# A change to a kernel

A Trainium2 kernel in raw Bass. Each change is traced through the code before it is run; then its result is given, and at the end why.

## The inputs

From the reference program:

~~~python
kernel_name = 'mk_cond_seq_d2_seqx_r2_dc1fb7'
~~~

The reference program's inputs, by name, type and shape:

~~~text
x: float32 [8, 512, 512]
condB_vol: float32 [8]
itok_B_34_63: int32 [8]
fside_Bx16xSxS_0: float32 [8, 16, 512, 512]
mask_Bx1xSxS_bk0: bool [8, 1, 512, 512]
L0_cond_w1: float32 [512, 2048]
L0_cond_b1: float32 [2048]
L0_cond_w2: float32 [2048, 512]
L0_cond_b2: float32 [512]
L0_cond_pd_w: float32 [512, 4]
L0_cond_pd_b: float32 [4]
L0_cond_vqc_w: float32 [2, 4, 3]
L0_cond_pu_w: float32 [4, 512]
L0_cond_pu_b: float32 [512]
L0_cond_q_scale: float32 [1]
L0_cond_ln_g: float32 [512]
L0_cond_ln_b: float32 [512]
L1_cond_W_ada: float32 [512, 1024]
L1_cond_b_ada: float32 [1024]
L1_cond_Wq: float32 [512, 512]
L1_cond_bq: float32 [512]
L1_cond_Wk: float32 [512, 512]
L1_cond_bk: float32 [512]
L1_cond_Wv: float32 [512, 512]
L1_cond_bv: float32 [512]
L1_cond_Wo: float32 [512, 512]
L1_cond_bo: float32 [512]
L1_cond_W1: float32 [512, 2048]
L1_cond_b1: float32 [2048]
L1_cond_W2: float32 [2048, 512]
L1_cond_b2: float32 [512]
L1_cond_g2: float32 [512]
L1_cond_beta2: float32 [512]
~~~

## The kernel

This version passes the check below. Parts that the changes do not touch are left out, as marked.

~~~python
from contextlib import ExitStack
import numpy as np
import concourse.bass as bass
from concourse import mybir
F32 = mybir.dt.float32
F32R = mybir.dt.float32r
BF16 = mybir.dt.bfloat16
U8 = mybir.dt.uint8
I32 = mybir.dt.int32
ALU = mybir.AluOpType
ACT = mybir.ActivationFunctionType
AX = mybir.AxisListType
P = 128
B, S, D, F, H = 8, 512, 512, 2048, 16
HD = D // H
KT = D // P
TT = S // P
FT = F // P
WIRES, LAYERS = 4, 2
DIM = 2 ** WIRES
# ... lines 21 to 38 left out
def wait_apart(eng, passed, *waits):
    for sem, value in waits:
        eng.wait_ge(sem, value)
    eng.sem_inc(passed, 1)
class Chain:
    def __init__(self, eng, sem):
        self.eng, self.sem, self.base, self.n = eng, sem, 0, 0
    def at(self, base):
        self.base, self.n = base, 0
    def step(self, ins):
        self.n += 1
        ins.then_inc(self.sem, 1)
    def wait(self):
        self.eng.wait_ge(self.sem, self.base + self.n)
    def __call__(self, ins):
        self.step(ins)
        self.wait()
class Setup:
    LOADS = 11
    def __init__(self, nc, ctx, take, keep, t, consts, scratch, banks, w_pass, ada_row, ampt, prob):
        sb = lambda n, s, d=F32: take(f"su_{n}", s, d)
        sem = lambda n: ctx.enter_context(nc.semaphore(f"su_{n}"))
        NV = LAYERS * WIRES * DIM + 4
# ... lines 62 to 69 left out
        self.vw = sb("vw", [DIM, LAYERS * WIRES * 3])
        self.vcoef, self.vprod = sb("vcoef", [DIM, 2, LAYERS * WIRES * 3]), sb("vprod", [DIM, 2, LAYERS * WIRES * 3])
# ... lines 72 to 75 left out
        self.zs = sb("zs", [2 * DIM + WIRES, 3, 2 * DIM])[2 * DIM:, :, :]
        self.s_in, self.ident_in, self.wada_in, self.bada_in, self.chain, self.reduced, self.sines, self.sigmoid, \
            self.silu, self.gates_set, self.circuit_mm, self.circuit_set, self.ada_mm, self.ada_rows, self.stored = map(sem, (
                "in", "ident_in", "wada_in", "bada_in", "chain", "reduced", "sines", "sigmoid",
                "silu", "gates_set", "circuit_mm", "circuit_set", "ada_mm", "ada_rows", "stored"))
    def load_ident(self, sp):
        sp.dma_start(self.keep.ident[:, :], self.consts["ident"]).then_inc(self.ident_in, 16)
    def load(self, sp):
        t, c = self.t, self.consts
        loads = [
            (self.freq[:, :], c["freqs"]), (self.voff[:, :], c["voff"]), (self.vcoef[:, :, :], c["vcoef"]),
            *((self.zs[:, i, :], c["zsign"]) for i in range(3)),
            (self.steps_i[:, :], t["itok_B_34_63"].partition_broadcast(P)),
            (self.vol[:, :], t["condB_vol"].partition_broadcast(P)),
            (self.qs[:, :], t["L0_cond_q_scale"].partition_broadcast(P)),
            (self.vw[:, :], t["L0_cond_vqc_w"].rearrange("l w a -> (l w a)").partition_broadcast(DIM)),
# ... lines 92 to 96 left out
        sp.dma_start(self.ada.rearrange("p a n -> p (a n)"), t["L1_cond_b_ada"].partition_broadcast(B)).then_inc(self.bada_in, 16)
    def load_wada(self, sp, half):
        if half == 1:
            sp.wait_ge(self.ada_mm, 1)
        src = self.t["L1_cond_W_ada"].rearrange("(k p) n -> p k n", p=P)[:, :, half * D:(half + 1) * D]
# ... lines 102 to 106 left out
    def reduce_angle(self, link, ang, off, turns):
        nc = self.nc
        link(nc.vector.tensor_tensor(turns, ang, off, ALU.add))
        link(nc.vector.tensor_scalar(turns, turns, INV_2PI, None, ALU.mult))
        link(nc.vector.tensor_scalar(turns, turns, ROUND, None, ALU.add))
        link(nc.vector.tensor_scalar(turns, turns, ROUND, None, ALU.subtract))
        for c in (C1, C2, C3):
            link(nc.vector.scalar_tensor_tensor(ang, turns, -c, ang, ALU.mult, ALU.add))
        link(nc.vector.tensor_tensor(ang, ang, off, ALU.add))
        return nc.vector.tensor_scalar(ang, ang, PI_BELOW, -PI_BELOW, ALU.min, ALU.max)
    def choices(self, dve, link):
# ... lines 118 to 120 left out
        link(nc.vector.tensor_scalar(keep.take_f[:, :], keep.take_q[:, :], -1.0, 1.0, ALU.mult, ALU.add))
        link(nc.vector.scalar_tensor_tensor(self.qs[:, :], self.qs[:, :], -1.0, self.qs[:, :], ALU.mult, ALU.max))
        link(nc.vector.tensor_scalar(keep.q_factor[:, :], keep.take_q[:, :], self.qs[:, 0:1], None, ALU.mult))
    def embedding_angles(self, dve, link):
        nc = self.nc
        link(nc.vector.tensor_copy(self.steps[:, :], self.steps_i[:, :]))
        link(nc.vector.tensor_scalar(self.steps[:, :], self.steps[:, :], 4000.0 / 100.0, None, ALU.mult))
        for k in range(KT):
            link.step(nc.vector.tensor_scalar(self.ang[:, k, :], self.steps[:, :], self.freq[:, k % 2:k % 2 + 1], None, ALU.mult))
        link.step(nc.vector.memset(self.off[:, 0:2, :], 0.0))
        link(nc.vector.memset(self.off[:, 2:4, :], PI / 2))
        self.reduce_angle(link, self.ang[:, :, :], self.off[:, :, :], self.turns[:, :, :]).then_inc(self.reduced, 1)
    def circuit_phases(self, dve, link):
        nc, vang = self.nc, self.vang
        n = LAYERS * WIRES * DIM
        theta = self.vw[:, :].rearrange("p (g a) -> p g a", a=3)[:, :, 1:2].to_broadcast([DIM, LAYERS * WIRES, DIM])
        link.step(nc.vector.tensor_scalar(vang[:, 0:n].rearrange("p (g b) -> p g b", b=DIM), theta, 0.5, None, ALU.mult))
        for c in range(2):
            link(nc.vector.tensor_tensor(self.vprod[:, c, :], self.vcoef[:, c, :], self.vw[:, :], ALU.mult))
        for c in range(2):
            for d in range(2):
                link(nc.vector.tensor_reduce(vang[:, n + 2 * c + d:n + 2 * c + d + 1], self.vprod[:, c, :], AX.X, ALU.add))
        self.reduce_angle(link, vang[:, :], self.voff[:, :], self.vturn[:, :]).then_inc(self.reduced, 1)
    def gate_products(self, dve, link):
        nc = self.nc
        n = LAYERS * WIRES * DIM
        dve.wait_ge(self.sines, 2)
        g = self.vsin[:, 0:n].rearrange("p (l u v b) -> p l u v b", l=LAYERS, u=2, v=2)
        for l in range(LAYERS):
            link(nc.vector.tensor_tensor(self.pair[:, l, :, :], g[:, l, :, 0, :], g[:, l, :, 1, :], ALU.mult))
        link(nc.vector.tensor_tensor(self.gates[:, :, :], self.pair[:, :, 0, :], self.pair[:, :, 1, :], ALU.mult))
        for c in range(2):
            nc.vector.tensor_scalar(self.rot2[:, c, :], self.gates[:, 1, :], self.vsin[:, n + 1 - c:n + 2 - c], None, ALU.mult)\
                .then_inc(self.gates_set, 1)
    def embedding_silu(self, dve):
        dve.wait_ge(self.sigmoid, 1)
        self.nc.vector.tensor_tensor(self.sig[:, :, :], self.sig[:, :, :], self.sine[:, :, :], ALU.mult).then_inc(self.silu, 1)
    def circuit_out(self, dve, link):
        nc, keep, part = self.nc, self.keep, self.part
        n = LAYERS * WIRES * DIM
# ... lines 161 to 163 left out
        link.step(nc.vector.tensor_scalar(part[:, 0, :], im, sin_b, None, ALU.mult))
        link(nc.vector.tensor_scalar(part[:, 1, :], im, cos_b, None, ALU.mult))
        for i in range(3):
            for column, phase, op in ((0, cos_b, ALU.subtract), (1, sin_b, ALU.add)):
                nc.vector.scalar_tensor_tensor(keep.circuit[:, i, column * DIM:(column + 1) * DIM], re, phase, part[:, column, :],
                                               ALU.mult, op).then_inc(self.circuit_set, 1)
# ... lines 170 to 173 left out
    def ada_out(self, dve, link, half):
        nc, ada = self.nc, self.ada
        dve.wait_ge(self.bada_in, 16)
        dve.wait_ge(self.ada_mm, half + 1)
        bank = self.banks[1 - half][0:B, :]
        if half == 0:
            link(nc.vector.tensor_tensor(ada[:, 0, :], bank, ada[:, 0, :], ALU.add))
            nc.vector.tensor_scalar(ada[:, 0, :], ada[:, 0, :], 1.0, None, ALU.add).then_inc(self.ada_rows, 1)
        else:
            nc.vector.tensor_tensor(ada[:, 1, :], bank, ada[:, 1, :], ALU.add).then_inc(self.ada_rows, 1)
# ... lines 184 to 191 left out
    def circuit_products(self, pe, p_out):
        nc = self.nc
        pe.wait_ge(self.gates_set, 2)
        pe.wait_ge(p_out, 1)
# ... lines 196 to 199 left out
    def ada_product(self, pe, half):
# ... lines 201 to 205 left out
        mm.then_inc(self.ada_mm, 1)
# ... lines 207 to 213 left out
KB = 1024
class Memory:
    def __init__(self, nc):
        self.nc = nc
    def at(self, start, name, shape, dtype=F32):
        with ExitStack() as ctx:
            if start:
                ctx.enter_context(self.nc.sbuf_tensor(f"before_{name}", [P, start], U8))
            return ctx.enter_context(self.nc.sbuf_tensor(name, shape, dtype))
# ... lines 223 to 232 left out
XTH, XTL, XRES = 128 * KB, 136 * KB, 144 * KB
XIN, W_PASS, ROWS = 152 * KB, 160 * KB, 168 * KB
HIDDEN, STACK = 176 * KB, 188 * KB
ROW, PUB_ROW, PD, PT = 192 * KB, 196 * KB, 198 * KB, 200 * KB
SETUP, SMALL, COLUMNS = 202 * KB, 204 * KB, 204 * KB + 832
def ffn_stage(nc, ctx, mem, banks, small, keep, t, table, scratch, l0, out):
    L = "L0" if l0 else "L1"
# ... lines 240 to 243 left out
    at = lambda start, n, s, d=F32: mem.at(start, f"{L}_{n}", s, d)
    sem = lambda n: ctx.enter_context(nc.semaphore(f"{L}_{n}"))
    w1h, w1l = at(W1H, "w1h", [P, FT // TT, KT, TT * P], F32R), at(W1L, "w1l", [P, FT // TT, KT, TT * P], F32R)
    w2h, w2l = at(W2H, "w2h", [P, FT, D], F32R), at(W2L, "w2l", [P, FT, D], F32R)
    xin, xres, w_pass = at(XIN, "xin", [P, TT, D]), at(XRES, "xres", [P, TT, D]), at(W_PASS, "w_pass", [P, TT, D])
    xth, xtl = keep.xth, keep.xtl
    hid = [at(HIDDEN + i * 2 * KB, f"hid{i}", [P, S]) for i in range(2)]
    hh = [at(HIDDEN + (4 + i * 2) * KB, f"hh{i}", [P, S], F32R) for i in range(2)]
    hl = [at(HIDDEN + (8 + i * 2) * KB, f"hl{i}", [P, S], F32R) for i in range(2)]
    row, b2r = at(ROW, "row", [P, D]), at(ROW + 2 * KB, "b2r", [P, D])
    gain, offset = at(ROWS, "gain", [P, D]), at(ROWS + 2 * KB, "offset", [P, D])
    b1c = small("L0_b1c", [P, FT]) if l0 else at(COLUMNS, "b1c", [P, FT])
    stat, mv, power, rstd, shift = keep.stat, keep.mv, keep.power, keep.rstd, keep.shift
    turn, acc, misc = banks[0:2], banks[2:6], banks[6:8]
    consts_in, w_hi, w_lo = map(sem, ("consts_in", "w_hi", "w_lo"))
    x_in, xres_in, stored = map(sem, ("x_in", "xres_in", "stored"))
    turned, xt_hi, xt_lo = map(sem, ("turned", "xt_hi", "xt_lo"))
    h_mm, h_act, h_hi, h_lo, y_mm, y_out = map(sem, ("h_mm", "h_act", "h_hi", "h_lo", "y_mm", "y_out"))
    row_added, n_var, n_rstd, n_shift, normed = map(sem, ("row_added", "n_var", "n_rstd", "n_shift", "normed"))
    gained, affine_done, dve_chain = map(sem, ("gained", "affine_done", "dve_chain"))
    passed_dve, passed_pe = sem("passed_dve"), sem("passed_pe")
    if l0:
        pub_row = at(PUB_ROW, "pub_row", [P, D])
# ... lines 267 to 273 stand in the diff
        pdw, pdb = at(COLUMNS, "pdw", [P, KT, WIRES]), small("L0_pdb", [P, WIRES])
        angle, cos_sin = keep.angle, keep.cos_sin
        take = mem.run(SETUP, SMALL)
        pairs = take("L0_pairs", [P, 2, TT, 4])
        amp = keep.amp
        setup = Setup(nc, ctx, take, keep, t, table, scratch, misc, w_pass, ada_row, prob[0:WIRES, :], ampt)
        pd_set, p_mm, pt_out, p_turned, p_out, p_sig, halved, cs_out, amp_out, amp_turned, ampt_out, state_mm, \
            prob_hi, prob_out, up_mm, up_added, row_set, ada_in = map(sem, (
                "pd_set", "p_mm", "pt_out", "p_turned", "p_out", "p_sig", "halved", "cs_out", "amp_out", "amp_turned",
                "ampt_out", "state_mm", "prob_hi", "prob_out", "up_mm", "up_added", "row_set", "ada_in"))
    else:
        consts2_in = sem("consts2_in")
        gain0, offset0 = at(XTL, "gain0", [P, D]), at(XTL + 2 * KB, "offset0", [P, D])
        xin0 = at(W2H + 24 * KB, "xin0", [P, TT, D])
    across = lambda n: t[n].partition_broadcast(P)
    g, o = across("L0_cond_ln_g" if l0 else "L1_cond_g2"), across("L0_cond_ln_b" if l0 else "L1_cond_beta2")
    columns = (b1c[:, :], b1.rearrange("(m p) -> p m", p=P))
    wide = [(b2r[:, :], b2.partition_broadcast(P)), (gain[:, :], g), (offset[:, :], o)]
    if l0:
        urgent = [columns, (pdw[:, :, :], t["L0_cond_pd_w"].rearrange("(k p) n -> p k n", p=P))]
        consts = wide + [(pub_row[:, :], across("L0_cond_pu_b")), (pdb[:, :], across("L0_cond_pd_b"))]
# ... lines 295 to 307 left out
    w_in = [] if l0 else [sem(f"w_in{c}") for c in range(CH)]
# ... lines 309 to 311 left out
    if not l0:
        passed = [at((W2H, HIDDEN + 8 * KB, W2H + 8 * KB)[c], f"passing{c}", [P, TT, D]) for c in range(EARLY)]
        passing = passed + [(xres, w_pass)[c % 2] for c in range(EARLY, CH)]
    x_count = lambda b: (b - AHEAD) * KT
    if l0:
# ... lines 317 to 319 left out
        ring = [at((W_PASS, XRES)[i // TT] + i % TT * 2 * KB, f"ring{i}", [P, KT, P]) for i in range(2 * TT)]
        ring_in = [sem(f"ring_in{i}") for i in range(2 * TT)]
        x0_in = [sem(f"x0_in{k}") for k in range(KT)]
        urgent_in = sem("urgent_in")
# ... lines 324 to 334 left out
    def on_sync(sp):
# ... lines 336 to 343 left out
        def load_x(b):
            sp.dma_start(xin[:, :, :], rows(x_src[b])).then_inc(x_in, 16)
        def batch(b, first, last, ahead=None):
            if not last and (l0 or not first):
                sp.wait_ge(turned, x_count(b) + KT)
                load_x(b + 1)
            if l0 and last:
                ahead()
            if not first:
                store(b - 1)
                sp.wait_ge(stored, b * 16)
            else:
                sp.wait_ge(w_lo, len(pieces) if l0 else CH)
            sp.dma_start(xres[:, :, :], rows(x_src[b])).then_inc(xres_in, 16)
# ... lines 358 to 363 stand in the diff
        def start(ahead):
            def body(b, first, last):
                batch(b, first, last, ahead)
            def load_piece(n):
                sp.dma_start(piece(n)[3], piece(n)[0]).then_inc(ring_in[n % len(ring)], 16)
            setup.load_ident(sp)
            for k in range(KT):
                cut = slice(k * P, (k + 1) * P)
                sp.dma_start(xin[:, :, cut], rows(x_src[0])[:, :, cut]).then_inc(x0_in[k], 16)
                if k == 1:
                    load_piece(0)
            load_piece(1)
# ... lines 376 to 380 left out
            setup.load(sp)
# ... lines 382 to 388 left out
            setup.load_wada(sp, 0)
            each_batch(sp, body)
        def early(part):
            if part == 0:
                sp.dma_start(xin0[:, :, :], rows(x_src[0])).then_inc(x_in, 16)
# ... lines 394 to 418 left out
    def on_gpsimd(pool):
# ... lines 420 to 422 left out
        def norm_tile(buf, n, i, g, o):
            pool.wait_ge(normed, n * TT + i + 1)
            nc.gpsimd.tensor_tensor(buf[:, i, :], buf[:, i, :], g, ALU.mult).then_inc(gained, 1)
            pool.wait_ge(gained, n * TT + i + 1)
            nc.gpsimd.tensor_tensor(buf[:, i, :], buf[:, i, :], o, ALU.add).then_inc(affine_done, 1)
# ... lines 428 to 435 left out
        def body(b, first, last):
            if l0 and not first:
                tail(b - 1)
            if not l0 and not last:
                norm(xin, b + 1, gain[:, :], offset[:, :])
            pool.wait_ge(xres_in, b * 16 + 16)
            if l0:
                pool.wait_ge(row_set, b + 1)
            for i in range(TT):
                nc.gpsimd.tensor_tensor(xres[:, i, :], xres[:, i, :], (row if l0 else b2r)[:, :], ALU.add)\
                    .then_inc(row_added, 1)
# ... lines 447 to 468 left out
    def on_scalar(act):
# ... lines 470 to 485 left out
        def norm(buf, n):
            for i in range(TT):
                norm_tile(buf, n, i)
        def turn_out_of(b, k):
            act.wait_ge(turned, x_count(b) + k + 1)
            nc.scalar.activation(xth[:, k, :], turn[k % 2][:, :], ACT.Copy).then_inc(xt_hi, 1)
        def turn_out(b):
            for k in range(KT):
                turn_out_of(b, k)
        def run(beside=None):
            def body(b, first, last):
# ... lines 497 to 504 stand in the diff
                        act.wait_ge(h_lo, b * FT + m - 1)
                    if l0 and first and m == 0:
                        act.wait_ge(urgent_in, 16 * len(urgent))
                    nc.scalar.activation(hid[m % 2][:, :], turn[m % 2][:, :], func, bias=b1c[:, m:m + 1]).then_inc(h_act, 1)
                    if l0 and first and m == 1:
                        inputs()
                    if l0 and first and m < 7:
                        for n in range(4 * m + 4, 4 * m + 8):
                            round_piece(n)
                    if not l0 and first and m in SPLITS:
                        split_weights(SPLITS[m])
                    if l0 and first and m == 4:
                        setup.take_sines(act)
                    if l0 and first and m == 5:
                        setup.take_sigmoid(act)
# ... lines 520 to 523 left out
                    if l0 and m == 5:
                        act.wait_ge(p_out, b + 1)
                        nc.scalar.activation(angle[:, :, :], angle[:, :, :], ACT.Sigmoid).then_inc(p_sig, 1)
# ... lines 527 to 536 left out
                    if not l0 and not last and m == 8:
                        norm(xin, b + 1)
# ... lines 539 to 552 left out
    def on_vector(dve):
        link = Chain(dve, dve_chain)
        setup_link = Chain(dve, setup.chain) if l0 else None
        def split(c, k):
            _, hi, lo = chunks[c]
            dve.wait_ge(w_hi, KT * c + k + 1)
            ins = nc.vector.tensor_tensor(lo[:, k, :], passing[c][:, k, :], hi[:, k, :].bitcast(F32), ALU.subtract)
# ... lines 560 to 568 left out
        def norm_stats(buf, n):
            for i in range(TT):
                link.step(nc.vector.bn_stats(stat[:, i, :], buf[:, i, :]))
            wait_apart(dve, passed_dve, (dve_chain, link.base + link.n))
            for i in range(TT):
                link.step(nc.vector.bn_aggr(mv[:, i, :], stat[:, i, :]))
            link.wait()
            nc.vector.tensor_scalar(mv[:, :, 1], mv[:, :, 1], EPS, None, ALU.add).then_inc(n_var, 1)
        def norm_shift(n):
            dve.wait_ge(n_rstd, n + 1)
            nc.vector.scalar_tensor_tensor(shift[:, :], mv[:, :, 0], -1.0, rstd[:, :], ALU.mult, ALU.mult)\
# ... lines 580 to 585 left out
            for k in range(KT):
                turn_out_of(b, k)
        def circuit_row(b, first):
            if not first:
                dve.wait_ge(row_added, b * TT)
            link(nc.vector.tensor_scalar(row[:, :], b2r[:, :], keep.take_f[:, bass.ds(b, 1)], None, ALU.mult))
            nc.vector.scalar_tensor_tensor(row[:, :], pub_row[:, :], keep.q_factor[:, bass.ds(b, 1)], row[:, :],
                                           ALU.mult, ALU.add).then_inc(row_set, 1)
        def circuit_inputs(b):
            dve.wait_ge(p_turned, b + 1)
            halves = misc[1][:, 0:TT * 2 * WIRES].rearrange("p (t a w) -> p t w a", t=TT, a=2)
            link(nc.vector.tensor_reduce(angle[:, :, :], halves, AX.X, ALU.add))
# ... lines 598 to 603 stand in the diff
            nc.vector.tensor_scalar(cos_sin[:, 0, :, :], cos_sin[:, 1, :, :], -1.0, PI / 2, ALU.mult, ALU.add)\
                .then_inc(halved, 1)
        def circuit_amplitudes(b):
            dve.wait_ge(cs_out, b + 1)
            for h in range(2):
                for i in range(2):
                    one = cos_sin[:, i, :, 2 * h:2 * h + 1].to_broadcast([P, TT, 2])
                    two = cos_sin[:, :, :, 2 * h + 1].rearrange("p c t -> p t c")
                    link(nc.vector.tensor_tensor(pairs[:, h, :, 2 * i:2 * i + 2], one, two, ALU.mult))
            for i in range(4):
                ins = nc.vector.tensor_tensor(amp[:, :, 4 * i:4 * i + 4],
                                              pairs[:, 0, :, i:i + 1].to_broadcast([P, TT, 4]),
                                              pairs[:, 1, :, :], ALU.mult)
# ... lines 617 to 621 left out
        def circuit_add(b, i):
            dve.wait_ge(up_mm, b * TT + i + 1)
            dve.wait_ge(row_added, b * TT + i + 1)
            nc.vector.scalar_tensor_tensor(xres[:, i, :], misc[i % 2][:, :], keep.q_factor[:, bass.ds(b, 1)],
                                           xres[:, i, :], ALU.mult, ALU.add).then_inc(up_added, 1)
        def setup_step(m):
            if m == 1:
                setup.choices(dve, setup_link)
                setup.embedding_angles(dve, setup_link)
            if m == 2:
                setup.circuit_phases(dve, setup_link)
            if m == 5:
                setup.gate_products(dve, setup_link)
            if m == 6:
                setup.embedding_silu(dve)
                dve.wait_ge(consts_in, 16 * len(consts))
                circuit_row(0, True)
            if m == 7:
                setup.circuit_out(dve, setup_link)
            if m == 9:
                setup.ada_out(dve, setup_link, 0)
            if m == 11:
                setup.ada_out(dve, setup_link, 1)
        def run(beside=None):
            if l0:
                for k in range(KT):
                    turn_out_of(0, k)
                    if k == 1:
                        rest_of_piece(0)
                rest_of_piece(1)
                dve.wait_ge(urgent_in, 16 * len(urgent))
                link(nc.vector.memset(pd_zero[:, :, :], 0.0))
                link(nc.vector.tensor_copy(pd[:, :, :], pd_zero[:, :, :]))
                link(nc.vector.tensor_copy(pd[:, :, 0:WIRES], pdw[:, :, :]))
                nc.vector.tensor_tensor(pd[:, :, WIRES:2 * WIRES], pdw[:, :, :], pd[:, :, 0:WIRES].bitcast(F32),
                                        ALU.subtract).then_inc(pd_set, 1)
                rest_of_piece(2)
                rest_of_piece(3)
# ... lines 660 to 667 stand in the diff
                if l0 and not first:
                    circuit_row(b, first)
                for m in range(FT):
                    dve.wait_ge(h_act, b * FT + m + 1)
                    if not (first and m < 2):
                        dve.wait_ge(y_mm, b * FT + m - 1)
                    nc.vector.tensor_copy(hh[m % 2][:, :], hid[m % 2][:, :]).then_inc(h_hi, 1)
                    dve.wait_ge(h_hi, b * FT + m + 1)
                    nc.vector.tensor_tensor(hl[m % 2][:, :], hid[m % 2][:, :], hh[m % 2][:, :].bitcast(F32), ALU.subtract)\
                        .then_inc(h_lo, 1)
                    if l0 and first and m < 7:
# ... lines 679 to 682 left out
                    if l0 and first:
                        setup_step(m)
                    if l0 and not first:
                        if m == 0:
                            dve.wait_ge(y_out, b * TT)
                            norm_stats(xres, 2 * b - 2)
                        if m == 2:
                            norm_shift(2 * b - 2)
                        if m == 5:
                            dve.wait_ge(affine_done, b * 2 * TT - TT)
                            norm_stats(xres, 2 * b - 1)
# ... lines 694 to 701 stand in the diff
                            circuit_amplitudes(b)
                        if m == 11:
                            circuit_halves(b)
                        if m >= 12:
                            circuit_add(b, m - 12)
                    if not l0 and not last:
                        if m == 5:
                            dve.wait_ge(x_in, b * 16 + 32)
                            norm_stats(xin, b + 1)
                        if m == 7:
                            norm_shift(b + 1)
# ... lines 713 to 717 left out
                for i in range(TT):
                    if l0:
                        dve.wait_ge(up_added, b * TT + i + 1)
                        nc.vector.scalar_tensor_tensor(xres[:, i, :], acc[i][:, :], keep.take_f[:, bass.ds(b, 1)],
                                                       xres[:, i, :], ALU.mult, ALU.add).then_inc(y_out, 1)
                    else:
                        dve.wait_ge(row_added, b * TT + i + 1)
                        nc.vector.tensor_tensor(xres[:, i, :], acc[i][:, :], xres[:, i, :], ALU.add).then_inc(y_out, 1)
                assert link.n == links, (link.n, links)
# ... lines 727 to 733 left out
        def first_stats():
            dve.wait_ge(x_in, 16)
# ... lines 736 to 738 left out
    def on_tensor(pe):
        def turn_in(b, k, ahead, buf=xin, x_ready=None):
            if k == 0 and (ahead or not l0):
                if x_ready:
                    x_ready()
                elif l0:
                    pe.wait_ge(x_in, b * 16)
                else:
                    pe.wait_ge(affine_done, b * TT + TT)
            if ahead and k < 2:
# ... lines 749 to 751 left out
            if l0 and not ahead:
# ... lines 753 to 762 left out
            split_product(pe, turn[m % 2][:, :], [(w1h[:, c, k, cut], w1l[:, c, k, cut], xth[:, k, :], xtl[:, k, :])
                                                  for k in range(KT)]).then_inc(h_mm, 1)
        def down(b, m, first):
            if first and (l0 or m % TT == 0):
                pe.wait_ge(w_lo, ready(1, m))
            pe.wait_ge(h_lo, b * FT + m + 1)
            if m == 0 and not first:
                pe.wait_ge(y_out, b * TT)
            for i in range(TT):
                cut = slice(i * P, (i + 1) * P)
                pe.matmul(acc[i][:, :], hh[m % 2][:, cut], w2h[:, m, :], start=m == 0, stop=False)
                pe.matmul(acc[i][:, :], hl[m % 2][:, cut], w2h[:, m, :], start=False, stop=False)
# ... lines 775 to 789 stand in the diff
                mm.then_inc(amp_turned, 1)
            if m == 11:
                wait_apart(pe, passed_pe, (ampt_out, b + 1))
                pe.matmul(misc[1][0:6 * DIM, :], keep.circuit[:, :, :].rearrange("p i j -> p (i j)"), ampt,
                          start=True, stop=True)\
                    .then_inc(state_mm, 1)
            if m >= 12:
                i = m - 12
                if i == 0:
                    pe.wait_ge(prob_out, b + 1)
                if i == 0 and first:
                    pe.wait_ge(setup.ada_rows, 2)
                if i >= 2:
                    pe.wait_ge(up_added, b * TT + i - 1)
                pe.matmul(misc[i % 2][:, :], stack[:, i * P:(i + 1) * P], keep.zpu[:, :], start=True, stop=True)\
                    .then_inc(up_mm, 1)
        def setup_step(m):
            if m == 6:
                setup.circuit_products(pe, p_out)
            if m == 8:
                pe.wait_ge(setup.circuit_set, 7)
                setup.ada_product(pe, 0)
            if m == 10:
                pe.wait_ge(setup.ada_rows, 1)
            if m == 11:
                setup.ada_product(pe, 1)
        def run(beside=None, x_after=None, x_ready=None):
            def inputs():
                for k in range(KT):
                    pe.matmul(misc[0][:, :], pd[:, k, :], xth[:, k, :], start=k == 0, stop=False)
                    mm = pe.matmul(misc[0][:, :], pd[:, k, :], xtl[:, k, :], start=False, stop=k == KT - 1)
                mm.then_inc(p_mm, 1)
# ... lines 822 to 830 stand in the diff
                    pe.wait_ge(xt_lo, x_count(b) + KT)
                for m in range(FT):
                    up(b, m, first)
                    if l0 and first and m == 1:
                        pe.wait_ge(pd_set, 1)
                        inputs()
                    if not l0 and first:
                        beside(m)
                    if m >= 2:
                        down(b, m - 2, first)
                    if l0:
                        circuit(b, m, first)
# ... lines 843 to 845 left out
                    for k in (2 * half, 2 * half + 1):
                        if not last:
                            turn_in(b + 1, k, True)
                        elif l0:
                            turn_in(b + 1, k, True, x_after, x_ready)
                    down(b, FT - 2 + half, first)
            if l0:
                pe.wait_ge(setup.ident_in, 16)
                for k in range(KT):
                    turn_in(0, k, False)
            each_batch(pe, body)
        return {"run": run}
# ... lines 858 to 864 stand in the diff
    with eng.Fori(0, (B - 2) // 2) as i:
        body(i * 2 + 1, 1, False, False)
        body(i * 2 + 2, 0, False, False)
    body(B - 1, (B - 1) % 2, False, True)
def attention_stage(nc, ctx, mem, banks, small, keep, t, scratch, ffn0, ffn1):
    GROUP, BLOCKS, PHASES = 4, H // 4 * TT, H // 4
    UNITS, PHASE, SLOTS = GROUP * BLOCKS, GROUP * TT, 16
    QH, QL, KH, KL = range(4)
    KEYS = {0: (1, 1), 4: (2, 0), 5: (2, 1), 6: (3, 0), 7: (3, 1), 10: (4, 0), 11: (4, 1), 15: (5, 0)}
    OUTS = {1: (0,), 2: (1,), 3: (2, 3)}
    VALUES = {9: 0, 12: 1, 13: 2, 14: 3}
    TURNS, LAST_TURNS = {5: 0, 6: 1, 8: 3}, {9: 0, 10: 1, 11: 2, 12: 3}
# ... lines 877 to 880 left out
    at = lambda start, n, s, d=F32: mem.at(start, f"at_{n}", s, d)
    sem = lambda n: ctx.enter_context(nc.semaphore(f"at_{n}"))
    weight = {n: (at(W1H + i * 8 * KB, f"w{n}h", [P, KT, D], F32R), at(W1L + i * 8 * KB, f"w{n}l", [P, KT, D], F32R))
              for i, n in enumerate("kqvo")}
    xin0, xin8, xres = at(W2H, "xin0", [P, TT, D]), at(W2H + 24 * KB, "xin8", [P, TT, D]), at(XRES, "xres", [P, TT, D])
    xin = [at((W_PASS, XIN)[i] + 4 * KB, f"xin{i + 1}", [P, 2, D]) for i in range(2)]
    nat = [at(W2H + (8 + 8 * i) * KB, f"nat{i}", [P, 4, S], F32R) for i in range(2)]
    v = [at(W2H + 24 * KB, "v0", [P, KT, D]), at(ROWS, "v1", [P, KT, D])]
    bias = at(W2L, "bias", [P, SLOTS, S])
    xth = [keep.xth, at(W2H, "xth1", [P, KT, S], F32R)]
    xtl = [keep.xtl, at(HIDDEN + 8 * KB, "xtl1", [P, KT, S], F32R)]
    cth, ctl = at(W_PASS, "cth", [P, KT, S], F32R), at(XIN, "ctl", [P, KT, S], F32R)
    mask8, mask = at(PUB_ROW, "mask8", [P, TT, S], U8), at(ROW, "mask", [P, TT, S], BF16)
    pt = at(HIDDEN, "pt", [P, GROUP, KT, P])
    over_by, normal = at(PT, "over_by", [P, S]), at(SETUP, "normal", [P, S])
# ... lines 896 to 899 left out
    bor = at(PD, "bor", [P, D])
    turn, score, gen, ctx_ps = banks[0:2], banks[2:6], banks[6], banks[7]
    s0, s1 = ffn0["sems"], ffn1["sems"]
    consts_in, w_hi, w_lo, bq_set = map(sem, ("consts_in", "w_hi", "w_lo", "bq_set"))
    w_in = [sem(f"w_in{i}") for i in range(4)]
    x_in, xres_in, stored, mask_in, mask_set = map(sem, ("x_in", "xres_in", "stored", "mask_in", "mask_set"))
    bias_in = [[sem(f"bias_in{r}{i}") for i in range(2)] for r in range(4)]
    masked, score_mm, scored, exped, turned, pt_even, pt_odd, pv_mm = map(sem, (
        "masked", "score_mm", "scored", "exped", "turned", "pt_even", "pt_odd", "pv_mm"))
    x_mm, nat_mm, v_mm, o_mm, over_mm = map(sem, ("x_mm", "nat_mm", "v_mm", "o_mm", "over_mm"))
    xt_hi, xt_lo, nat_hi, nat_lo, v_out, o_out, over_out = map(sem, (
        "xt_hi", "xt_lo", "nat_hi", "nat_lo", "v_out", "o_out", "over_out"))
    inv_set, spread_set, normed, ct_hi, ct_lo, res_ready = map(sem, (
        "inv_set", "spread_set", "normed", "ct_hi", "ct_lo", "res_ready"))
    passed_dve, passed_sp = sem("passed_dve"), sem("passed_sp")
    columns = lambda n: t[f"L1_cond_{n}"].rearrange("(m p) -> p m", p=P)
    consts = [(bqc[:, :], columns("bq")), (bkc[:, :], columns("bk")), (bvc[:, :], columns("bv")),
              (bor[:, :], t["L1_cond_bo"].partition_broadcast(P))]
    passing = [at((XIN, W_PASS, XIN, W_PASS)[c], f"passing{c}", [P, KT, D]) for c in range(4)]
# ... lines 919 to 921 left out
    def following(b, m, last):
        if m + 1 < BLOCKS:
            return b, m + 1
        return None if last else (b + 1, 0)
    def sync(sp, f0, f1):
        def load_weights(c):
            sp.dma_start(passing[c][:, :, :], chunks[c][0]).then_inc(w_in[c], 16)
        def load_bias(b, m, i):
            tile, u = divmod(m, TT)
            h = GROUP * tile + 2 * i
            src = t["fside_Bx16xSxS_0"][b, h:h + 2, u * P:(u + 1) * P, :].rearrange("h p n -> p h n")
            sp.dma_start(bias[:, m % 4 * 4 + 2 * i:m % 4 * 4 + 2 * i + 2, :], src).then_inc(bias_in[m % 4][i], 16)
# ... lines 934 to 942 stand in the diff
            sp.dma_start(mask8[:, :, :], rows(t["mask_Bx1xSxS_bk0"][0, 0])).then_inc(mask_in, 16)
            sp.wait_ge(s0["y_mm"], (B - 1) * FT + TT)
            sp.dma_start(xin0[:, :, :], rows(scratch["x1"][0])).then_inc(x_in, 16)
            for i in range(2):
                load_bias(0, 0, i)
            sp.wait_ge(w_lo, 1)
            load_weights(2)
        f0["start"](ahead)
        for m in range(1, 4):
            sp.wait_ge(s0["y_mm"], (B - 1) * FT + TT * (m + 1))
            for i in range(2):
# ... lines 954 to 957 left out
        def body(b, odd, first, last):
            for m in range(BLOCKS):
# ... lines 960 to 967 left out
                if m == 4 and not last:
# ... lines 969 to 972 left out
                    for i in range(2):
                        sp.dma_start(xin[i][:, :, :], rows(scratch["x1"][b + 1])[:, 2 * i:2 * i + 2, :]).then_inc(x_in, 16)
# ... lines 975 to 979 left out
                if m == 9:
                    if first:
                        sp.wait_ge(s0["stored"], 16 * B)
# ... lines 983 to 1005 left out
    def gpsimd(pool, f0, f1):
        def add_mask(b, m):
            if m < TT:
                pool.wait_ge(mask_set, b * TT + m + 1)
            for j in range(GROUP):
# ... lines 1011 to 1013 left out
                nc.gpsimd.tensor_tensor(tile, tile, mask[:, m % TT, :], ALU.add).then_inc(masked, 1)
        def body(b, odd, first, last):
            for m in range(BLOCKS):
# ... lines 1017 to 1026 left out
                if m == 13:
                    pool.wait_ge(xres_in, b * 16 + 16)
                    for i in range(TT):
                        nc.gpsimd.tensor_tensor(xres[:, i, :], xres[:, i, :], bor[:, :], ALU.add).then_inc(res_ready, 1)
# ... lines 1031 to 1040 left out
    def scalar(act, f0, f1):
# ... lines 1042 to 1053 left out
        def values(b, odd, i, bank, rows_done=False):
            act.wait_ge(v_mm, b * TT + i + 1)
            if rows_done:
                act.wait_ge(s0["affine_done"], B * 2 * TT)
# ... lines 1058 to 1064 left out
        def turn_out(b, m, j, first):
# ... lines 1066 to 1068 left out
            nc.scalar.activation(pt[:, j, :, :].rearrange("p k q -> p (k q)"), turn[0][:, :], ACT.Copy).then_inc(pt_even, 1)
# ... lines 1070 to 1095 left out
        def body(b, odd, first, last):
            for m in range(BLOCKS):
# ... lines 1098 to 1115 left out
                after = following(b, m, last)
# ... lines 1117 to 1149 left out
    def vector(dve, f0, f1):
        def split(c, k):
            _, hi, lo = chunks[c]
            dve.wait_ge(w_hi, KT * c + k + 1)
            if c == 1:
                ins = nc.vector.scalar_tensor_tensor(lo[:, k, :], passing[c][:, k, :], Q_SCALE, hi[:, k, :].bitcast(F32),
                                                     ALU.mult, ALU.subtract)
            else:
                ins = nc.vector.tensor_tensor(lo[:, k, :], passing[c][:, k, :], hi[:, k, :].bitcast(F32), ALU.subtract)
            if k == KT - 1:
                ins.then_inc(w_lo, 1)
        def set_mask(b, u, first):
            if u == 0:
                dve.wait_ge(mask_in, b * 16 + 16)
            if first:
                dve.wait_ge(s0["row_added"], B * TT)
            else:
                dve.wait_ge(masked, b * UNITS - UNITS + GROUP * (BLOCKS - TT + u + 1))
            nc.vector.tensor_scalar(mask[:, u, :], mask8[:, u, :], MASKED, None, ALU.mult).then_inc(mask_set, 1)
# ... lines 1169 to 1171 left out
        def nat_lo_of(b, tile, query, bank):
            dve.wait_ge(nat_hi, nat_count(b, tile, query))
            hi, lo = (QH, QL) if query else (KH, KL)
            nc.vector.scalar_tensor_tensor(nat[tile % 2][:, lo, :], bank[:, :], (bqc if query else bkc)[:, tile:tile + 1],
                                           nat[tile % 2][:, hi, :].bitcast(F32), ALU.add, ALU.subtract).then_inc(nat_lo, 1)
        def output(b, i, bank):
            dve.wait_ge(o_mm, b * TT + i + 1)
            dve.wait_ge(res_ready, b * TT + i + 1)
            nc.vector.tensor_tensor(xres[:, i, :], bank[:, :], xres[:, i, :], ALU.add).then_inc(o_out, 1)
        def scores(b, m, j):
            n = GROUP * m + j
            slot = n % SLOTS
            wait_apart(dve, passed_dve, (masked, b * UNITS + n + 1), (score_mm, b * UNITS + n + 1))
            nc.vector.tensor_tensor_reduce(bias[:, slot, :], score[j][:, :], bias[:, slot, :], -1.0, -MASKED,
                                           ALU.add, ALU.min, neg_top[:, slot:slot + 1]).then_inc(scored, 1)
        def turn_out(b, m, j, first):
# ... lines 1188 to 1190 left out
            nc.vector.tensor_copy(pt[:, j, :, :].rearrange("p k q -> p (k q)"), turn[1][:, :]).then_inc(pt_odd, 1)
        def inverse(b, phase, alone=False):
# ... lines 1193 to 1197 left out
            nc.vector.tensor_copy(spread, inv[:, :].unsqueeze(2).to_broadcast([P, PHASE, HD])).then_inc(spread_set, 1)
        def normalize(b, phase):
            dve.wait_ge(pv_mm, b * BLOCKS + TT * phase + TT)
            dve.wait_ge(over_out, b * PHASES + phase + 1)
            nc.vector.tensor_tensor(normal[:, :], ctx_ps[:, :], over_by[:, :], ALU.mult).then_inc(normed, 1)
        def context_lo(b, phase):
            dve.wait_ge(ct_hi, b * PHASES + phase + 1)
            nc.vector.scalar_tensor_tensor(ctl[:, phase, :], normal[:, :], bvc[:, phase:phase + 1],
                                           cth[:, phase, :].bitcast(F32), ALU.add, ALU.subtract).then_inc(ct_lo, 1)
        def beside(m):
# ... lines 1208 to 1210 left out
            if m == 8:
                dve.wait_ge(consts_in, 16 * len(consts))
                nc.vector.tensor_scalar(bqc[:, :], bqc[:, :], Q_SCALE, None, ALU.mult).then_inc(bq_set, 1)
# ... lines 1214 to 1223 left out
        def body(b, odd, first, last):
            for m in range(BLOCKS):
                phase, u = divmod(m, TT)
                after = following(b, m, last)
# ... lines 1228 to 1289 left out
    def tensor(pe, f0, f1):
# ... lines 1291 to 1297 left out
        def turn_x(b, k, bank, last=False):
            if k == 0 and last:
                pe.wait_ge(s1["affine_done"], TT)
            elif k == 0:
                pe.wait_ge(x_in, b * 32 + 16)
            for i in range(TT):
                tile = xin8[:, i, :] if last else xin[i // 2][:, i % 2, :]
# ... lines 1305 to 1333 left out
        def scores(b, m, first=False):
# ... lines 1335 to 1346 left out
        def context(b, odd, m, first):
# ... lines 1348 to 1354 left out
            for k in range(KT):
                for j in range(GROUP):
                    h = GROUP * tile + j
                    mm = pe.matmul(ctx_ps[j * HD:(j + 1) * HD, u * P:(u + 1) * P], v[odd][:, k, h * HD:(h + 1) * HD],
                                   pt[:, j, k, :], start=k == 0, stop=k == KT - 1)
# ... lines 1360 to 1418 left out
        f0["run"](x_after=xin0, x_ready=lambda: pe.wait_ge(x_in, 16))
        pe.wait_ge(s0["xt_lo"], B * KT + KT)
        pe.wait_ge(s0["up_added"], B * TT)
# ... lines 1422 to 1431 left out
        pe.wait_ge(s0["y_out"], B * TT)
# ... lines 1433 to 1435 left out
        def body(b, odd, first, last):
            for m in range(BLOCKS):
                after = following(b, m, last)
# ... lines 1439 to 1467 left out
class Keep:
    def __init__(self, nc, ctx):
# ... lines 1470 to 1472 left out
        self.zpu = ctx.enter_context(nc.sbuf_tensor("zpu", [6 * DIM, D], F32R))
# ... lines 1474 to 1477 left out
    def place(self, mem, small):
        self.xth, self.xtl = mem.at(XTH, "xth", [P, KT, S], F32R), mem.at(XTL, "xtl", [P, KT, S], F32R)
# ... lines 1480 to 1482 left out
        self.angle, self.cos_sin = small("angle", [P, TT, WIRES]), small("cos_sin", [P, 2, TT, WIRES])
        self.inv = self.angle[:, :, :].rearrange("p t w -> p (t w)")
        self.neg_top = self.cos_sin[:, 0, :, :].rearrange("p t w -> p (t w)")
        self.amp = self.sums[:, :].rearrange("p (t n) -> p t n", n=DIM)
def build(nc, t, consts, out):
    scratch = {"x1": nc.dram_tensor("x1_scratch", (B, S, D), F32, kind="Internal").ap(),
               "x2": nc.dram_tensor("x2_scratch", (B, S, D), F32, kind="Internal").ap(),
               "ada": nc.dram_tensor("ada_scratch", (B, 2 * D), F32, kind="Internal").ap()}
# ... lines 1491 to 1496 left out
        first = ffn_stage(nc, ctx, mem, banks, small, keep, t, consts, scratch, True, scratch["x1"])
        last = ffn_stage(nc, ctx, mem, banks, small, keep, t, consts, scratch, False, out)
# ... lines 1499 to 1515 left out
def circuit_constants():
    bit = lambda i, w: i >> (WIRES - 1 - w) & 1
    def permuted(l):
        to = []
        for i in range(DIM):
            v = [bit(i, w) for w in range(WIRES)]
            for c in range(WIRES):
                if v[c]:
                    v[(c + l + 1) % WIRES] ^= 1
            to.append(sum(x << (WIRES - 1 - w) for w, x in enumerate(v)))
# ... lines 1526 to 1529 left out
    voff = np.zeros((DIM, LAYERS * WIRES * DIM + 4), np.float64)
    vcoef = np.zeros((DIM, 2, LAYERS * WIRES * 3), np.float64)
    for k in range(DIM):
        for w in range(WIRES):
            for i in range(DIM):
                voff[k, w * DIM + i] = entry[bit(from1[k], w), bit(i, w)]
                voff[k, (WIRES + w) * DIM + i] = entry[bit(i, w), bit(k, w)]
            vcoef[k, 0, w * 3 + 2] = 0.5 if bit(from1[k], w) else -0.5
            vcoef[k, 0, (WIRES + w) * 3] = 0.5 if bit(k, w) else -0.5
            vcoef[k, 1, w * 3] = 0.5 if bit(k, w) else -0.5
        n = LAYERS * WIRES * DIM
        ones = bin(k).count("1")
        voff[k, n:] = [0.0, np.pi / 2, -np.pi / 2 * ones, np.pi / 2 - np.pi / 2 * ones]
    sign = np.array([[1.0 - 2.0 * bit(to2[j], w) for j in range(DIM)] for w in range(WIRES)])
    return voff, vcoef, np.concatenate([sign, sign], axis=1)
def constants():
    voff, vcoef, zsign = circuit_constants()
    half = D // 2
# ... lines 1548 to 1554 left out
def kernel(**inputs):
# ... lines 1556 to 1559 left out
    for name in _INS:
        a = np.ascontiguousarray(inputs[name])
# ... lines 1562 to 1566 left out
    out = nc.dram_tensor("out", (B, S, D), F32, kind="ExternalOutput").ap()
# ... lines 1568 to 1570 left out
~~~

## The check

Each version is built for the chip and then run in the instruction-level simulator with its race detector on. The run must end, and the outputs must be finite and agree with the reference within bounds. A version can fail by a data race, a semaphore race, a deadlock, NaN or inf, wrong values, a read of memory that it has not written, or a refusal by the build. The simulator fills memory that was never written with NaN and refuses most reads of bytes that still belong to an earlier tile.

## Change 1, to the kernel above

~~~diff
--- before.py
+++ after.py
@@ -267,7 +267,9 @@
         ada_row = at(ROWS + 4 * KB, "ada_row", [P, 2, D])
         pd = at(PD, "pd", [P, KT, P], F32R)
         pd_zero = row[:, :].rearrange("p (k n) -> p k n", k=KT)
-        pt = at(PT, "pt", [2 * WIRES, S])
+        pt, unused = at(PT, "pt", [2 * WIRES, S]), at(PT, "unused", [P, S])
+        pd_across = at(W_PASS, "pd_across", [P, D, WIRES])
+        pd_in = sem("pd_in")
         amp_prob = at(STACK, "amp_prob", [4 * DIM, S])
         ampt, prob = amp_prob[0:DIM, :], amp_prob[2 * DIM:4 * DIM, :]
         stack = at(STACK + 2 * KB, "stack", [6 * DIM, S], F32R)
@@ -358,6 +360,8 @@
             if l0 and first:
                 setup.load_wada(sp, 1)
                 setup.store_rows(sp)
+                across_all = t["L0_cond_pd_w"].rearrange("d w -> (d w)").partition_broadcast(P)
+                sp.dma_start(pd_across[:, :, :].rearrange("p d w -> p (d w)"), across_all).then_inc(pd_in, 16)
             if l0:
                 sp.dma_start(ada_row[:, :, :].rearrange("p a n -> p (a n)"),
                              scratch["ada"][b].partition_broadcast(P)).then_inc(ada_in, 16)
@@ -497,8 +501,6 @@
                 def inputs():
                     act.wait_ge(p_mm, b + 1)
                     nc.scalar.activation(pt[:, :], misc[0][0:2 * WIRES, :], ACT.Copy).then_inc(pt_out, 1)
-                if l0 and not first:
-                    inputs()
                 for m in range(FT):
                     act.wait_ge(h_mm, b * FT + m + 1)
                     if not (first and m < 2):
@@ -598,6 +600,17 @@
             link(nc.vector.tensor_tensor(angle[:, :, :], angle[:, :, :],
                                          pdb[:, :].unsqueeze(1).to_broadcast([P, TT, WIRES]), ALU.add))
             nc.vector.tensor_scalar(angle[:, :, :], angle[:, :, :], 10.0, -10.0, ALU.min, ALU.max).then_inc(p_out, 1)
+        def next_inputs(b, i):
+            if i == 0:
+                wait_apart(dve, passed_dve, (x_in, b * 16), (pd_in, 16))
+            for w in range(WIRES):
+                link.step(nc.vector.tensor_tensor_reduce(unused[:, :], xin[:, i, :], pd_across[:, :, w], 1.0, 0.0, ALU.mult, ALU.add,
+                                                         angle[:, i, w:w + 1]))
+            if i == TT - 1:
+                link.wait()
+                link(nc.vector.tensor_tensor(angle[:, :, :], angle[:, :, :],
+                                             pdb[:, :].unsqueeze(1).to_broadcast([P, TT, WIRES]), ALU.add))
+                nc.vector.tensor_scalar(angle[:, :, :], angle[:, :, :], 10.0, -10.0, ALU.min, ALU.max).then_inc(p_out, 1)
         def circuit_angles(b):
             dve.wait_ge(p_sig, b + 1)
             link(nc.vector.tensor_scalar(cos_sin[:, 1, :, :], angle[:, :, :], PI, 0.5, ALU.mult, ALU.mult))
@@ -660,8 +673,10 @@
             ahead = link.n
             def body(b, first, last):
                 if l0:
-                    links = 1 + 2 + 1 + 4 + (0 if first else 4 * TT)
-                    link.at(ahead if first else ahead + 8 + (b - 1) * (8 + 4 * TT))
+                    following = 0 if last else TT * WIRES + 1
+                    links = 1 + (2 if first else 0) + 1 + 4 + (0 if first else 4 * TT) + following
+                    rest = TT * WIRES + 1
+                    link.at(ahead if first else ahead + 8 + rest + (b - 1) * (6 + 4 * TT + rest))
                 else:
                     links = 0 if last else 2 * TT
                     link.at(ahead + b * 2 * TT)
@@ -694,8 +709,10 @@
                         if m == 6:
                             norm_shift(2 * b - 1)
                     if l0:
-                        if m == 3:
+                        if m == 3 and first:
                             circuit_inputs(b)
+                        if 8 <= m < 8 + TT and not last:
+                            next_inputs(b + 1, m - 8)
                         if m == 5:
                             circuit_angles(b)
                         if m == 7:
@@ -775,15 +792,15 @@
                 mm = pe.matmul(acc[i][:, :], hh[m % 2][:, cut], w2l[:, m, :], start=False, stop=m == FT - 1)
             mm.then_inc(y_mm, 1)
         def circuit(b, m, first):
-            if m == 2:
-                if not first:
-                    pe.wait_ge(up_added, b * TT)
-                wait_apart(pe, passed_pe, (pt_out, b + 1))
+            if m == 2 and first:
+                pe.wait_ge(pt_out, 1)
                 for i in range(TT):
                     mm = pe.transpose(misc[1][:, i * 2 * WIRES:(i + 1) * 2 * WIRES], pt[:, i * P:(i + 1) * P],
                                       keep.ident[0:2 * WIRES, 0:2 * WIRES])
                 mm.then_inc(p_turned, 1)
             if m == 9:
+                if not first:
+                    pe.wait_ge(up_added, b * TT)
                 pe.wait_ge(amp_out, b * 4 + 4)
                 for i in range(TT):
                     mm = pe.transpose(misc[0][0:DIM, i * P:(i + 1) * P], amp[:, i, :], keep.ident[:, :])
@@ -822,9 +839,6 @@
             def body(b, first, last):
                 if l0:
                     pe.wait_ge(xt_lo, b * KT + KT)
-                    if not first:
-                        pe.wait_ge(up_added, b * TT)
-                        inputs()
                 elif first:
                     x_ready()
                 else:
@@ -858,7 +872,7 @@
     sems = {n: s for n, s in (("turned", turned), ("xt_lo", xt_lo), ("y_mm", y_mm), ("y_out", y_out), ("h_act", h_act),
                               ("stored", stored), ("affine_done", affine_done), ("w_lo", w_lo), ("x_in", x_in))}
     if l0:
-        sems.update(row_set=row_set, row_added=row_added, p_mm=p_mm, up_added=up_added, ada_mm=setup.ada_mm)
+        sems.update(row_set=row_set, row_added=row_added, p_out=p_out, up_added=up_added)
     return {"sync": on_sync, "gpsimd": on_gpsimd, "scalar": on_scalar, "vector": on_vector, "tensor": on_tensor, "sems": sems}
 def each_pair(eng, body):
     body(0, 0, True, False)
@@ -934,9 +948,8 @@
         def ahead():
             sp.wait_ge(s0["turned"], B * KT)
             load_weights(0)
-            sp.wait_ge(s0["ada_mm"], 2)
+            sp.wait_ge(s0["p_out"], B)
             load_weights(1)
-            sp.wait_ge(s0["p_mm"], B)
             for dst, src in consts:
                 sp.dma_start(dst, src).then_inc(consts_in, 16)
             sp.wait_ge(s0["row_set"], B)
~~~

### Trace

1. The diff, hunk by hunk.
- 267: `unused` [P,S] at PT (200 KB), `pd_across` [P,512,4] at W_PASS (160 KB), semaphore `pd_in`.
- 358 (sync): after `load_wada(sp, 1)` and `store_rows(sp)`, a DMA fills `pd_across` and raises `pd_in`.
- 497 (scalar): `inputs()` is removed for batches after the first.
- 598 (vector): new `next_inputs` reads `xin` and `pd_across`, writes `unused` and `angle`, raises `p_out`.
- 660: the `links` constants and chain bases change.
- 694: `circuit_inputs` runs in the first batch only; `next_inputs(b + 1, m - 8)` runs at m = 8..11 unless last.
- 775 (tensor): the pt transposes run in the first batch only; the `up_added` wait moves to m == 9.
- 822 (tensor): the wait and `inputs()` for later batches are removed.
- 858, 934: `p_out` replaces `p_mm` and `ada_mm` as the gate for attention's loads.

2. Sizes. `pd_across` holds 512·4·4 = 8192 bytes, 160 to 168 KB, exactly up to ROWS. `unused` holds 2048 bytes, 200 to 202 KB, exactly up to SETUP. Neither spills into its neighbour.

3. Chain counts. First batch: circuit_row 1, circuit_inputs 2, circuit_angles 1, amplitudes 4, next_inputs 16 + 1 = 17, total 25. The constant is 1+2+1+4+0+17 = 25, and the next base is ahead + 8 + 17, also 25. Middle batch: 1+1+4+16+17 = 39; the stride is 6+16+17 = 39. Last: 1+1+4+16 = 22, and the formula gives 22. The assert holds in all three.

4. Who overwrites `xin` while `next_inputs` reads it? The DMA for x of batch b+2 waits for `turned` of batch b+1. Those transposes come after PE's `down(b, 13)`, which waits `h_lo` at b·16+14. DVE reaches that increment only after m = 11, where `link.wait()` covers the reads. The next load is ordered behind the reads, and attention's `load_weights(0)` into XIN is too, through `turned` at B·KT.

5. Is the wait value for `x_in` right? Batch 0 uses `x0_in`, so load_x(1) brings `x_in` to 16. `next_inputs(1, 0)` waits for 16, and the middle case `next_inputs(4, 0)` waits for 64 after four loads. The last, batch 7, waits for 112 after seven loads. These values agree.

6. Who fills `pd_across`, and can that happen before its reader? The reader is DVE in batch 0, m = 8: `if 8 <= m < 8 + TT and not last: next_inputs(b + 1, m - 8)`, with i = 0, which performs `wait_apart(dve, passed_dve, (x_in, b * 16), (pd_in, 16))`. The only increment of `pd_in` is the sync engine's new DMA. In batch 0 the sync queue runs load_x(1), the `w_lo` wait, the `xres` load, then `setup.load_wada(sp, 1)`, then `setup.store_rows(sp)`, then that DMA.

7. Sync passes `load_wada(sp, 1)` when `ada_mm` reaches 1. PE's `setup_step(8)` gives that: it waits `circuit_set` at 7, work done by DVE at m = 7 in `circuit_out`, then runs `ada_product(pe, 0)`. DVE has done m = 7, so this part proceeds even with DVE standing at m = 8.

8. `store_rows` comes next. Its body is left out. Its name, the `ada_rows` and `stored` semaphores, and the reader `scratch["ada"][b]` show that it stores the rows of `ada` to DRAM. Those rows are completed by DVE in `ada_out`: half 0 is called at `if m == 9`, half 1 at `if m == 11`, each ending in `.then_inc(self.ada_rows, 1)`. The Trainium skill's DMA page says that a semaphore wait for a DMA happens on the issuing sequencer before dispatch. A correct store therefore makes sync itself wait for `ada_rows`, to 2 for both halves; even a wait for 1 needs DVE at m = 9.

9. Does DVE reach m = 9? Its stream is in order, and `next_inputs(1, 0)` at m = 8 stands ahead of `setup_step(9)`. With `pd_in` at 0 it does not pass. The cycle is: DVE m = 8 waits `pd_in` 16; `pd_in` needs the sync DMA; the DMA stands behind `store_rows`; `store_rows` needs `ada_rows`; `ada_rows` needs DVE m = 9 and 11. Nothing in the cycle comes from another engine.

10. Could the omitted body avoid the wait? A store issued before the rows are final would race with DVE's writes of `ada` in the passing version, so a wait there is required. The W_PASS bytes point the same way: `w_pass` is still needed by `ada_product` for half 1 at PE m = 11. A `pd_across` load issued before `ada_mm` reaches 2 would overwrite the weights. A safe fill of this address can thus never precede DVE m = 8: PE `up(0, 10)` and `up(0, 11)` rely on `hid` and `h_lo` progress that DVE supplies, and PE m = 10 waits `ada_rows` 1. The conflict holds by memory as well as by semaphore.

11. The rest of the engines. ACT stops on `h_lo` and PE on `h_lo` once DVE stands still. Pool in batch 0 waits for inputs already supplied or for later work. None of them raises `pd_in`.

12. Remaining places. `pt` and `unused` share bytes, but the only `pt` reads end before `p_turned`, which DVE waits for at m = 3. `angle` is overwritten from m = 8, after `circuit_angles` at m = 5. Its sigmoid was waited for through `p_sig`. `p_out` counts 1 from `circuit_inputs` and 7 from `next_inputs`, giving B = 8 for attention. The four reductions into `unused` have no wait between them; they rewrite scratch bytes on one engine, and they are issued only after the blocked wait.

13. Weighing. The cycle of steps 6 to 10 arises in the first batch on every schedule and precedes every new vector read. It rests on the unseen `store_rows` only so far as a store must wait for its rows. An overwrite of `w_pass` would follow only if that wait were absent. The forecast is a run that stops with DVE at m = 8 waiting for `pd_in` and sync waiting for `ada_rows`.

Verdict before the run: it deadlocks (chance of passing: 4 in 100).

### Result

The version deadlocked.

~~~text
DeadlockException: Deadlock detected!
simulate(): machine quiescent with 6 timeline(s) still parked — deadlock:
  Core 0: DVE waits for SP, SP waits for DVE.
  The program has branches, so an instruction said to be still to come may never run.
  Core 0: DVE is stuck at I-4271 (EventSemaphore, just before kernel.py:607): L0_pd_in (Sem126) is 0 and must be >= 16. SP I-143 (DMACopy, kernel.py:364) would add 16, but comes 1 instruction after I-141, where SP is stuck.
  Core 0: SP is stuck at I-141 (DMACopy, kernel.py:105): su_ada_rows (Sem140) is 0 and must be >= 2. DVE I-4285 (TensorScalarPtr, kernel.py:181) would add 1, but comes 14 instructions after I-4271, where DVE is stuck; 1 more instruction would add to it.
  Core 0: ACT is stuck at I-2028 (EventSemaphore, just before kernel.py:510): L0_h_mm (Sem110) is 11 and must be >= 12. PE I-7808 (Matmult, kernel.py:212) would add 1, but comes 12 instructions after I-7796, where PE is stuck; 36 more instructions would add to it.
  Core 0: PE is stuck at I-7796 (EventSemaphore, just before kernel.py:210): su_ada_rows (Sem140) is 0 and must be >= 1. DVE I-4285 (TensorScalarPtr, kernel.py:181) would add 1, but comes 14 instructions after I-4271, where DVE is stuck; 1 more instruction would add to it.
  Core 0: PL is stuck at I-1174 (TensorTensor, kernel.py:426): L0_n_var (Sem117) is 0 and must be >= 1. DVE I-4414 (TensorScalarPtr, kernel.py:578) would add 1, but comes 102 instructions after I-4271, where DVE is stuck; 5 more instructions would add to it.
~~~

## Trying a fix

Step 9 found it: DVE I-4271 holds `L0_pd_in` at 0 of 16 before `ada_out`, while SP I-141 wants `su_ada_rows` 2. With the fill left behind `store_rows`, the reductions in batch 0 must follow DVE's `ada_out` at m = 11; moving the fill would hit `w_pass`. The unwaited writes of `unused` from step 12 get waits too.

~~~diff
--- before.py
+++ after.py
@@ -605,6 +605,6 @@
                 wait_apart(dve, passed_dve, (x_in, b * 16), (pd_in, 16))
             for w in range(WIRES):
-                link.step(nc.vector.tensor_tensor_reduce(unused[:, :], xin[:, i, :], pd_across[:, :, w], 1.0, 0.0, ALU.mult, ALU.add,
-                                                         angle[:, i, w:w + 1]))
+                link(nc.vector.tensor_tensor_reduce(unused[:, :], xin[:, i, :], pd_across[:, :, w], 1.0, 0.0, ALU.mult, ALU.add,
+                                                    angle[:, i, w:w + 1]))
             if i == TT - 1:
                 link.wait()
@@ -712,6 +712,6 @@
                         if m == 3 and first:
                             circuit_inputs(b)
-                        if 8 <= m < 8 + TT and not last:
-                            next_inputs(b + 1, m - 8)
+                        if m >= 12 and not last:
+                            next_inputs(b + 1, m - 12)
                         if m == 5:
                             circuit_angles(b)
~~~

DVE now supplies both `ada_rows` before it waits for `pd_in` at m = 12, so sync can issue the fill. Chain counts stay 25, 39 and 22, and `p_out` still reaches B. The risk is `xin`: its last reads move to m = 15, and the next load waits for all four turns. Turns 2 and 3 likely need DVE's later `xt_lo`, through left-out lines. That order looks forced, because two banks serve four turns. Chance of passing: 80 in 100.

The patched version passed the check.

The pass bears out the move to m = 12; the patched version was not run on a chip. It is a cure, but it also moves the reductions in batches 1 to 6, where `pd_in` is already 16, giving up their place beside m = 8 to 11. No run tested the waits on `unused` alone. DVE I-4271 does not hold `L0_pd_in` at 0: it waits for it, and the fill that would raise it stands behind SP I-141. "moving the fill would hit `w_pass`" is too wide: a fill after `ada_mm` 2 would not. The order of `xt_lo` before turns 2 and 3 rests on left-out lines.

## Why change 1 failed

The rule is that a queue does not pass an unmet wait; it comes from the message and the code. The Trainium skill's DMA page adds that a DMA's semaphore wait is held on the issuing sequencer, and its hang page lists unsatisfiable waits as a cause of hangs. Before the change `circuit_inputs` in batch 0 waited for `p_turned`, raised by PE, and for nothing behind `store_rows`. A chip would hang too (not run).

The trace in hindsight. Step 9 decided it, on the queue order set out in step 6; step 8 inferred the `ada_rows` wait from left-out `store_rows`, and the message confirms it with the value 2. Step 11 is false in "ACT stops on `h_lo` and PE on `h_lo`": ACT stopped on `L0_h_mm` (11, needing 12) and PE on `su_ada_rows` (0, needing 1). Step 10 reaches the right end partly on a wrong ground: `hid` is written by ACT, and `L0_h_mm` at 11 shows that `up(0, 10)` finished with DVE stopped at m = 8. What holds the half 1 product back is PE's wait for `ada_rows` 1, which that step also names. The chain totals 25, 39 and 22 and the `x_in` values 16, 64 and 112 recount correctly. Step 12 left the unwaited reductions into `unused` open; the failing run never reached them. The patched version waits after each one; whether the check would have objected without those waits is not shown by either run.

To carry over. When a DMA is added behind existing work on an in-order queue, and another engine gets a new wait for it, check that everything ahead of that DMA can finish without instructions that stand after the new wait.
